# A change to a kernel

A Trainium2 kernel in raw Bass. Each change is traced through the code before it is run; then its result is given, and at the end why.

## The inputs

From the reference program:

~~~python
kernel_name = 'mk_conv_attn_hybrid_d2_conv_nhwc256_r4_748602'
~~~

The reference program's inputs, by name, type and shape:

~~~text
x: float32 [8, 16, 16, 64]
L0_conv_om_kernel: float32 [3, 3, 64, 27]
L0_conv_om_bias: float32 [27]
L0_conv_kernel: float32 [576, 64]
L0_conv_bias: float32 [1, 1, 1, 64]
L1_attn_ln_gamma: float32 [64]
L1_attn_ln_beta: float32 [64]
L1_attn_f_in_proj_w: float32 [256, 64]
L1_attn_f_conv_w: float32 [128, 1, 4]
L1_attn_f_conv_b: float32 [128]
L1_attn_f_x_proj_w: float32 [48, 128]
L1_attn_f_dt_proj_w: float32 [128, 16]
L1_attn_f_dt_proj_b: float32 [128]
L1_attn_f_A_log: float32 [128, 16]
L1_attn_f_D: float32 [128]
L1_attn_f_out_proj_w: float32 [64, 128]
L1_attn_b_in_proj_w: float32 [256, 64]
L1_attn_b_conv_w: float32 [128, 1, 4]
L1_attn_b_conv_b: float32 [128]
L1_attn_b_x_proj_w: float32 [48, 128]
L1_attn_b_dt_proj_w: float32 [128, 16]
L1_attn_b_dt_proj_b: float32 [128]
L1_attn_b_A_log: float32 [128, 16]
L1_attn_b_D: float32 [128]
L1_attn_b_out_proj_w: float32 [64, 128]
L1_ffn_W_gat: float32 [64, 16]
L1_ffn_att_src: float32 [4, 4]
L1_ffn_att_dst: float32 [4, 4]
L1_ffn_b_gat: float32 [16]
L1_ffn_ln_gamma: float32 [16]
L1_ffn_ln_beta: float32 [16]
L1_ffn_W1: float32 [4, 64, 128]
L1_ffn_b1: float32 [4, 128]
L1_ffn_W2: float32 [4, 128, 64]
L1_ffn_b2: float32 [4, 64]
L1_ffn_edge_index: int32 [2, 262144]
~~~

## The kernel

This version passes the check below. Parts that the changes do not touch are left out, as marked.

~~~python
from contextlib import ExitStack
import concourse.bass as bass
from concourse import mybir
P = 128
BATCH, HEIGHT, WIDTH, C = 8, 16, 16, 64
SEQ = HEIGHT * WIDTH
T = BATCH * SEQ
NT = T // P
K2 = 9
OM = 3 * K2
OMW = 32
DI, DS, DTR, TAPS = 128, 16, 16, 4
SEQP = SEQ + 2 * (TAPS - 1)
HALF = T // 2
# ... lines 15 to 32 left out
TPQ = NT // OMQ
DVE_TAPS = [5, 4] + [3] * (NT - 2)
NPO = T // P
W_AT = (0, 14, 28, 42, W)
WCH = len(W_AT) - 1
COUNT_AT, BASE_AT, TABLE_AT = (4, 7), 9, 13
HATS_AT = (2, 5, 8)
WC_MAX = max(b - a for a, b in zip(W_AT, W_AT[1:]))
POOL_NODES = 5
EARLY, MIDDLE = 2, 5
HEADS, EXP = 4, 4
HE = HEADS * EXP
ROW = HE + HEADS
# ... lines 46 to 51 stand in the diff
LW = 32
# ... lines 53 to 58 stand in the diff
F32 = mybir.dt.float32
BF16 = mybir.dt.bfloat16
I32 = mybir.dt.int32
# ... lines 62 to 67 stand in the diff
    def __call__(self, ins):
        self.go(ins)
        self.wait()
    def go(self, ins):
        self.n += 1
        ins.then_inc(self.sem, 1)
    def wait(self):
        self.eng.wait_ge(self.sem, self.n)
def program(nc, a, out):
    with ExitStack() as ctx:
        def sb(name, shape, dt=F32):
            return ctx.enter_context(nc.sbuf_tensor(name, shape, dt))
        def sem(name):
            return ctx.enter_context(nc.semaphore(name))
        ps = ctx.enter_context(nc.psum_tensor("ps", [P, 8, 512], F32))
        def banks(lo, n, parts=P):
            return ps[0:parts, lo:lo + n, :].rearrange("p b n -> p (b n)")
        class Arena:
            def __init__(self, name, words):
                self.mem, self.words, self.top = sb(name, [P, words]), words, 0
            def __call__(self, n, dt=F32, parts=P):
                lo, words = self.top, n if dt != BF16 else (n + 1) // 2
                self.top += words
                assert self.top <= self.words, self.top
                v = self.mem[0:parts, lo:lo + words]
                return v if dt == F32 else v.bitcast(dt)
        ident = sb("ident", [P, P])
# ... lines 95 to 104 left out
        sel = sb("sel", [96, 32], BF16)
# ... lines 106 to 115 left out
        xp_w = [sb(f"xp_w{d}", [P, 96]) for d in range(2)]
# ... lines 117 to 119 left out
        neg_a = [sb(f"neg_a{d}", [P, DS]) for d in range(2)]
# ... lines 121 to 141 left out
        hi_b = sb("hi_b", [P, LIST], BF16)
        lo_b = sb("lo_b", [P, LIST], BF16)
        key_i = sb("key_i", [P, CAP], I32)
        int_a = sb("int_a", [P, 3, CAP], I32)
        owner = sb("owner", [P, CAP])
        owner_b = sb("owner_b", [P, CAP], BF16)
        same = sb("same", [P, CAP])
        run = sb("run", [P, CAP])
        slot = sb("slot", [P, CAP])
        dig = sb("dig", [P, 2, CAP])
        base_b = sb("base_b", [P, P], BF16)
        ell = sb("ell", [P, 2, W])
        ell_i = sb("ell_i", [P, 3, W], I32)
# ... lines 155 to 160 stand in the diff
        nleft = sb("nleft", [P, 2])
        nleft_i = sb("nleft_i", [1, 2], I32)
        hrow = sb("hrow", [P, NPO, ROW])
        adst = sb("adst", [P, HEADS, NPO])
        atmp = sb("atmp", [P, NPO, HE])
        last = sb("last", [P, ROW])
        amax = sb("amax", [P, HEADS, NPO])
        mx = sb("mx", [P, HEADS, NPO])
        mcur = sb("mcur", [P, HEADS, NPO])
        den = sb("den", [P, HEADS, NPO])
        acc = sb("acc", [P, HEADS, EXP, NPO])
        g1 = sb("g1", [P, HEADS, NPO])
        g2 = sb("g2", [P, HEADS, NPO])
# ... lines 174 to 191 left out
        ar = Arena("arena", 26800)
# ... lines 193 to 195 left out
        s_t = [ar(2 * K2 * P).rearrange("p (n q) -> p n q", n=2 * K2) for _ in range(2)]
        xk = [ar(2 * K2 * C).rearrange("p (t n) -> p t n", t=2) for _ in range(2)]
        wy = ar(NT * K2 * HEIGHT).rearrange("p (t k y) -> p t k y", t=NT, k=K2)
        wy_end = ar.top
        ar.top = 0
# ... lines 201 to 206 left out
        assert ar.top <= (HI + LO) * HCH // 2
        ar.top = 0
        third, fourth = ar(QUARTER), ar(QUARTER)
        code, code_src, code_lo, code_hi = (ar(LIST, I32) for _ in range(4))
        counted = ar(LIST)
        ar.top = 0
# ... lines 213 to 217 left out
        assert ar.top <= (HI + LO) * HCH // 2
        ar.top = wy_end
        cw_b = [ar(TAPS * DI).rearrange("p (k c) -> p k c", k=TAPS) for _ in range(2)]
        om_t = s_t[1].rearrange("p n q -> p (n q)")[:, 0:TPQ * P]
        ar.top = 0
        xnt = ar(BATCH * SEQP).rearrange("p (b s) -> p b s", b=BATCH)
        x0_at = ar.top
        xs, zs, dtv, uu = ([ar(T)] for _ in range(4))
        bc3 = [ar(T, BF16) for _ in range(2)]
        wg_t = xs[0][0:HE, 0:2 * C]
        loop_at = ar.top
        da = [ar(HALF) for _ in range(2)]
        hh = [ar(HALF) for _ in range(2)]
        gg = [ar(HALF) for _ in range(2)]
        x1_at = ar.top
        for x in (xs, zs, dtv, uu):
            x.append(ar(T))
        ar.top = loop_at
        sp_ln = [ar(T)]
# ... lines 237 to 242 stand in the diff
        hid = [ar(HID * 8) for _ in range(2)]
        assert ar.top <= x0_at + 2 * T
        ar.top = x0_at + 2 * T
        a_e, b_e = (ar(HEADS * NPO * W).rearrange("p (h j w) -> p h j w", h=HEADS, j=NPO) for _ in range(2))
        eo = ar(NPO // 2 * EXP * C).rearrange("p (j e c) -> p j e c", j=NPO // 2, e=EXP)
        assert ar.top <= x1_at
        diff_t = b_e.rearrange("p h j w -> p (h j w)")[:, 0:T // 2]
        left_p = b_e.rearrange("p h j w -> p (h j w)")[:, 0:EXP * NPO * LW].rearrange("p (x j w) -> p x j w", x=EXP, j=NPO)
        ar.top = x1_at
        left_w = ar(HEADS * NPO * LW).rearrange("p (h j w) -> p h j w", h=HEADS, j=NPO)
        assert ar.top <= x1_at + T
        e_c = left_w.rearrange("p h j w -> p (h j w)")
        def chunk_products(wc):
            return prod[:, 0:HE * NPO * wc].rearrange("p (h x j w) -> p h x j w", h=HEADS, x=EXP, j=NPO)
        def chunk_exp(wc):
            return banks(2, 2)[:, 0:HEADS * NPO * wc].rearrange("p (h j w) -> p h j w", h=HEADS, j=NPO)
# ... lines 259 to 262 left out
        ar.top = x1_at + T
        prod = ar(HE * NPO * WC_MAX)
        ar.top = x1_at + 2 * T
# ... lines 266 to 269 left out
        cmp1, cmp2 = (ar(NPO * EXP * EXP).rearrange("p (j a b) -> p j a b", j=NPO, a=EXP) for _ in range(2))
        br = Arena("arena2", 10528)
        xpad = br(BATCH * (HEIGHT + 2) * (WIDTH + 2)).rearrange("p (b y x) -> p b y x", b=BATCH, x=WIDTH + 2)
        xc = br(T, parts=C).rearrange("p (b q) -> p b q", b=BATCH)
        wx = br(NT * K2 * WIDTH).rearrange("p (t k x) -> p t k x", t=NT, k=K2)
        xn2 = wx.rearrange("p t k x -> p (t k x)")[:, 0:NT * 2 * C].rearrange("p (t r c) -> p t r c", t=NT, r=2)
        s2_at = br.top
        s_buf.append(br(K2 * SEQ).rearrange("p (k y x) -> p k y x", k=K2, x=WIDTH))
        s_rows = [b.rearrange("p k y x -> p k (y x)") for b in s_buf]
        br.top = 0
        own_end = CAP * P // 2
        br.top = s2_at - 512
        sp_ln.append(br(T))
        sp_c.append(br(T))
        assert br.top <= br.words
        br.top = 0
        cs = [br(HALF) for _ in range(2)]
        bx = br(HALF)
        assert br.top <= own_end
        br.top = 0
        b2_rest = br(EXP * C, parts=64)
        b2_part = br(EXP * C, BF16, parts=96)
        br.top = own_end
        resb = br(NPO * C).rearrange("p (j c) -> p j c", j=NPO)
        nb = br(W * ROW).rearrange("p (w r) -> p w r", w=W)
        res_t = nb.rearrange("p w r -> p (w r)")[:, 0:NPO // 2 * P].rearrange("p (a q) -> p a q", q=P)
        cs.append(br(NPO * C))
# ... lines 297 to 302 stand in the diff
        row_d = nc.dram_tensor("state_rows", [2, 2 * DS, T], F32).ap()
        left_d = nc.dram_tensor("left_scratch", [1, P * (ROW + 1)], F32).ap()
        names = """x_in xb_ready edge_in wconv_in gb_in wmamba_in cw_in wffn_in att_in pool_step xdup_in ident_ready const_ready dve_step act_step
            xt_ready stats_ready pair_ready var_ready std_ready gn_ready xhat_ready xhat2_ready xc_ready
            ompad_ready omt_psum omt_ready om_ready om_read off_ready abs_step wx_ready
            hat_ready s_ready s2_ready st_psum st_ready xk_psum xk_ready conv_out t1_ready
            onehot_ready onehot_used hist_ready hist_out hist_back
            ln_var ln_std res_ready res_out res_back xn_ready xn2_ready xnt_psum xnt_ready taps_ready
# ... lines 311 to 317 stand in the diff
        s = {n: sem(n) for n in names}
        block = ctx.enter_context(nc.Block())
        PRE = ("f_", "b_")
        edge_v = a["edges"].rearrange("r (p e) -> r p e", p=P)
        @block.sync
        def _(sp):
            x_tiles = a["x"].rearrange("(t p) c -> p t c", p=P)
            for r in range(2):
                sp.dma_start(x_dup[:, :, r, :], x_tiles).then_inc(s["xdup_in"], 16)
            om_k = a["om_kernel"].rearrange("(y x) c n -> x c y n", x=3)
            for r in range(2):
                sp.dma_start(w_om2[C * r:C * r + C, :, 0:OM], om_k[r]).then_inc(s["wconv_in"], 16)
            sp.dma_start(w_om1[:, :, 0:OM], om_k[2]).then_inc(s["wconv_in"], 16)
            sp.dma_start(b_om[:], a["om_bias"].to_broadcast([P, OM])).then_inc(s["wconv_in"], 16)
            sp.dma_start(w_cv[:], a["kernel"].rearrange("(k c) n -> c k n", c=C)).then_inc(s["wconv_in"], 16)
            sp.dma_start(b_cv[:], a["bias"].to_broadcast([P, C])).then_inc(s["wconv_in"], 16)
# ... lines 334 to 336 left out
            for d, pre in enumerate(PRE):
                sp.dma_start(cw_b[d], a[pre + "conv_w"].to_broadcast([P, TAPS * DI])
# ... lines 339 to 341 left out
            for d, pre in enumerate(PRE):
                sp.dma_start(vec[d][:], a[pre + "vec"]).then_inc(s["wmamba_in"], 16)
                sp.dma_start(xd_w[d][:], a[pre + "xd_w"]).then_inc(s["wmamba_in"], 16)
                for r in range(3):
                    sp.dma_start(xp_w[d][:, 32 * r:32 * r + 32], a[pre + "xp_w"][:, DTR:DTR + 2 * DS]).then_inc(s["wmamba_in"], 16)
# ... lines 347 to 356 left out
            sp.dma_start(b2[:], a["b2"].to_broadcast([96, EXP * C])).then_inc(s["wffn_in"], 16)
            sp.dma_start(att[:].rearrange("p a n -> p (a n)"), a["att"].to_broadcast([P, 2 * HE])).then_inc(s["att_in"], 16)
            sp.dma_start(rows16[:].rearrange("p a n -> p (a n)"), a["rows16"].to_broadcast([P, 3 * HE])).then_inc(s["att_in"], 16)
# ... lines 360 to 363 left out
                sp.wait_ge(s["res_ready"], g + 1)
                sp.dma_start(res_d.rearrange("(t p) c -> p t c", p=P)[:, TPQ * g:TPQ * g + TPQ], x_tok[:, TPQ * g:TPQ * g + TPQ]).then_inc(s["res_out"], 16)
            sp.wait_ge(s["res_out"], 16 * (NT // TPQ))
            sp.wait_ge(s["xn_ready"], NT // TPQ)
            sp.dma_start(resb, res_d.rearrange("(p j) c -> p j c", p=P)).then_inc(s["res_back"], 16)
            sp.wait_ge(s["hist_ready"], 1)
            sp.dma_start(cnt_d.rearrange("g (h l) -> (g h) l", l=LO), hist_s[:]).then_inc(s["hist_out"], 16)
            sp.wait_ge(s["hist_out"], 16)
            sp.dma_start(cnt4[:], cnt_d.rearrange("g (p j) -> p g j", p=P)).then_inc(s["hist_back"], 16)
            def row_of(n, i0):
                d, c0 = n // (2 * DS), (n // DS) % 2 * HALF
                return row_d[d, i0:i0 + 1, c0:c0 + HALF].to_broadcast([P, HALF])
# ... lines 376 to 382 stand in the diff
                    sp.wait_ge(s["g_ready"], n - GROUP + 3)
                sp.dma_start(cs[n % GROUP], row_of(n, DS + n % DS)).then_inc(s[f"c_in{n % GROUP}"], 16)
            for d in range(2):
                sp.wait_ge(s["rows_kept"], 2 * d + 2)
                sp.dma_start(row_d[d], state_rows).then_inc(s["rows_out"], 16)
                sp.wait_ge(s["rows_out"], 16 * d + 16)
                if d == 0:
                    b_row(0)
                    for n in (0, 1, 3):
                        c_row(n)
            sp.wait_ge(s["dt_ready"], 2)
# ... lines 394 to 401 stand in the diff
            sp.dma_start(last[:], tab_d[LAST:T, :].to_broadcast([P, ROW])).then_inc(s["last_in"], 16)
            out_v = out.rearrange("(p j) c -> p j c", p=P)
            sp.wait_ge(s["late_ready"], 1)
            sp.dma_start(out_v[:, NPO // 2:NPO], t2[:, NPO // 2:NPO]).then_inc(s["out_done"], 16)
            sp.wait_ge(s["out2_ready"], 1)
            sp.dma_start(out_v[:, 0:POOL_NODES], t2[:, 0:POOL_NODES]).then_inc(s["out_done"], 16)
            sp.wait_ge(s["out_ready"], 1)
            sp.dma_start(out_v[:, POOL_NODES:NPO // 2], t2[:, POOL_NODES:NPO // 2]).then_inc(s["out_done"], 16)
            sp.wait_ge(s["out_done"], 48)
        @block.gpsimd
        def _(g):
            k = Link(g, s["pool_step"])
            k(g.memset(ident[:], 0.0))
            k(g.affine_select(out=ident[:], in_=ident[:], compare_op=ALU.not_equal, fill=1.0, base=0,
# ... lines 416 to 437 left out
            k(g.memset(sel[:], 0.0))
            for part in range(3):
                k(g.affine_select(out=sel[:], in_=sel[:], compare_op=ALU.not_equal, fill=1.0, base=-32 * part,
# ... lines 441 to 451 left out
            def tap_weights(d):
                for r in range(2):
                    rr, tap = slice(C * r, C * r + C), (r if d == 0 else 1 - r)
                    g.tensor_tensor(w_tap[d][rr], in_w[d][rr, 0:DI].unsqueeze(1).to_broadcast([C, TAPS // 2, DI]), cw_b[d][rr, tap:TAPS:2, :],
# ... lines 456 to 459 left out
            g.tensor_tensor(x_tok[:], x_tok[:], b_cv[:].unsqueeze(1).to_broadcast([P, NT, C]), ALU.add).then_inc(s["xb_ready"], 1)
            for i in range(NT):
# ... lines 462 to 465 left out
                kk, nk = slice(DVE_TAPS[i], K2), K2 - DVE_TAPS[i]
                g.tensor_tensor(s_buf[i % 2][:, kk], wy[:, i, kk].unsqueeze(3).to_broadcast([P, nk, HEIGHT, WIDTH]),
                                wx[:, i, kk].unsqueeze(2).to_broadcast([P, nk, HEIGHT, WIDTH]), ALU.mult).then_inc(s["s2_ready"], 1)
                if i == 3:
                    g.wait_ge(s["const_ready"], 1)
                    g.wait_ge(s["cw_in"], 96)
                    tap_weights(0)
                elif i == 5:
                    tap_weights(1)
                elif i == 7:
                    g.wait_ge(s["wmamba_in"], WMAMBA)
                    for d in range(2):
# ... lines 478 to 484 stand in the diff
                g.wait_ge(s["scan_ready"], n + 3)
                g.wait_ge(s[f"c_in{n % GROUP}"], 16 * (n // GROUP) + 16)
                g.wait_ge(s["g_used"], n + 1)
                g.tensor_tensor(gg[n % 2], hh[n % 2], cs[n % GROUP], ALU.mult).then_inc(s["g_ready"], 1)
            for d in range(2):
                g.wait_ge(s["mid_ready"], d + 1)
                g.tensor_tensor(bc3[d][0:32, :], r1[0:32, :], bc3[d][0:32, :], ALU.subtract).then_inc(s["bc_ready"], 1)
                g.wait_ge(s["dt_ready"], d + 1)
                g.tensor_tensor(uu[d], dtv[d], xs[d], ALU.mult).then_inc(s["uu_ready"], 1)
                if d == 0:
                    g.wait_ge(s["uu_ready"], 1)
                    own_b(0)
            g.wait_ge(s["bc_ready"], 2)
            g.wait_ge(s["uu_ready"], 2)
# ... lines 499 to 506 stand in the diff
            with g.If(rounds > 0):
                g.wait_ge(s["tab_out"], 16)
                with g.Fori(0, rounds) as r:
                    with g.Fori(0, 8) as c:
                        n = r * 8 + c
                        g.wait_ge(s["left_idx_ready"], n + 1)
                        g.wait_ge(s["pause_step"], n * 3 + 1)
                        g.tensor_tensor(pause[:, 0:1], pause[:, 2:3], pause[:, 2:3], ALU.add).then_inc(s["pause_step"], 1)
                        g.indirect_dma_start(out=left_row[:, 0:ROW], out_offset=None, in_=tab_d,
                                             in_offset=bass.IndirectOffsetOnAxis(ap=left_idx[:, 0:1], axis=0)).then_inc(s["left_row_in"], 16)
                        g.wait_ge(s["left_row_in"], n * 16 + 16)
                        g.wait_ge(s["pause_step"], n * 3 + 2)
# ... lines 519 to 523 left out
                        g.dma_start(left_all.rearrange("p e r -> p (e r)"), left_d.to_broadcast([P, P * (ROW + 1)])).then_inc(s["left_in"], 16)
# ... lines 525 to 534 left out
            k(g.tensor_tensor(ev, ev, gate[:, jj].rearrange("p j e -> p (j e)").unsqueeze(2).to_broadcast([P, POOL_NODES * EXP, C]), ALU.mult))
# ... lines 536 to 539 left out
        def _(pe):
            pe.wait_ge(s["ident_ready"], 1)
            pe.wait_ge(s["xdup_in"], 32)
            for i in range(NT):
                m = pe.transpose(ps[:, i // 4, (i % 4) * P:(i % 4) * P + P], x_dup[:, i].rearrange("p r c -> p (r c)"), ident[:])
# ... lines 545 to 564 left out
            def om_turn():
                pe.wait_ge(s["omt_ready"], 1)
                for i in range(TPQ):
                    m = pe.transpose(ps[:, 5, P * i:P * i + P], om_t[:, P * i:P * i + P], ident[:])
# ... lines 569 to 609 left out
            def stream(n, bank, c0=0):
                for _ in range(n):
                    pe.matmul(ps[:, bank, c0:512], tri[:], iota_n[:, c0 // 4:].unsqueeze(1).to_broadcast([P, 4, P - c0 // 4]), start=True, stop=True)
# ... lines 613 to 615 left out
            for n in range(4):
                xk_part(n)
                if n >= 2:
                    stream(XK_STREAM[n - 2], 4)
            for i in range(NT):
                pe.wait_ge(s["s_ready"], i + 1)
                pe.wait_ge(s["s2_ready"], i + 1)
                for q in range(3):
# ... lines 624 to 626 left out
                    for v in range(6):
                        t = 6 * q + v
                        m = pe.transpose(ps[:, 2 * (n % 2) + v // 4, (v % 4) * P:(v % 4) * P + P],
                                         s_rows[i % 2][:, t // 2, (t % 2) * P:(t % 2) * P + P], ident[:])
# ... lines 631 to 640 left out
                elif i == NT - 1:
# ... lines 642 to 651 left out
                if i in COUNT_AT:
                    hist_chunk(COUNT_AT.index(i))
                elif i == BASE_AT:
                    owners_before()
                elif i == TABLE_AT:
# ... lines 657 to 659 left out
            pe.wait_ge(s["ell_read"], 1)
            pe.transpose(ps[0:1, 4, 3 * P:4 * P], nleft[:, 0:1], ident[:]).then_inc(s["left_psum"], 1)
            for i in range(NT):
                if i == NT - TPQ:
                    stream(LN_STREAM, 3)
                if i in (0, NT - TPQ):
                    pe.wait_ge(s["xn2_ready"], 1 + (i > 0))
                m = pe.transpose(ps[:, i // 4, (i % 4) * P:(i % 4) * P + P], xn2[:, i].rearrange("p r c -> p (r c)"), ident[:])
# ... lines 668 to 673 left out
            stream(COPY_STREAM, 5)
            pe.wait_ge(s["xnt_ready"], 4)
            pe.wait_ge(s["taps_ready"], 4)
            def project_x(d):
                for hf in range(2):
# ... lines 679 to 686 left out
                    if d == 0 and hf == 0:
                        pe.wait_ge(s["res_back"], 16)
                        pe.wait_ge(s["left_known"], 1)
                        for a2 in range(NPO // 2):
                            m = pe.transpose(ps[:, 4 + a2 // 4, P * (a2 % 4):P * (a2 % 4) + P],
                                             resb[:, 2 * a2:2 * a2 + 2, :].rearrange("p j c -> p (j c)"), ident[:])
                        m.then_inc(s["rest_t_psum"], 1)
            def project_z(d):
                for hf in range(2):
# ... lines 696 to 703 left out
                    m.then_inc(s["z_psum"], 1)
            def project_bc_dt(d):
                for hf in range(2):
# ... lines 707 to 712 left out
                    for q in (2 * hf, 2 * hf + 1):
                        m = pe.matmul(ps[0:96, 4 - 4 * d + q, :], xp_w[d][:], xs[d][:, 512 * q:512 * q + 512], start=True, stop=True)
                    m.then_inc(s["dbc_psum"], 1)
                for hf in range(2):
                    for q in (2 * hf, 2 * hf + 1):
                        m = pe.matmul(ps[:, 4 * d + q, :], dt_w[d][:], xs[d][:, 512 * q:512 * q + 512], start=True, stop=True)
                    m.then_inc(s["dt_psum"], 1)
            project_x(0)
            pe.wait_ge(s["dtw_ready"], 2)
            project_bc_dt(0)
            project_x(1)
            project_bc_dt(1)
            project_z(0)
            project_z(1)
            def rows(n):
# ... lines 728 to 736 stand in the diff
                else:
                    pe.wait_ge(s["g_ready"], n + 3)
                for q in range(2):
                    m = pe.matmul(ps[:, 4 + q, :], ident[:], gg[n % 2][:, 512 * q:512 * q + 512], start=False, stop=True, skip_group_check=True)
                m.then_inc(s["g_used"], 1)
            def skip_path(blk):
                d, c0 = blk // 2, (blk % 2) * HALF
                for q in range(2):
                    pe.matmul(ps[:, 4 + q, :], diag_d[d][:], xs[d][:, c0 + 512 * q:c0 + 512 * q + 512], start=True, stop=True)
            def token_out(j, parts=slice(0, P)):
                j0, j1, bank = J_BANK[J_GROUP[j]]
                return ps[parts, bank, FOLD * (j - j0):FOLD * (j - j0) + FOLD]
            def out_rest(j):
                j0, j1, bank = J_BANK[J_GROUP[j]]
                pe.matmul(ps[:, bank, FOLD * (j - j0):FOLD * (j - j0) + 2 * FOLD], res_t[:, j // 2, :], fold, start=(j == j0), stop=True,
                          skip_group_check=True)
            def out_forward(j):
                pe.matmul(token_out(j), zs[0][:, j:T:NPO], o_w[0][:], start=False, stop=True, skip_group_check=True)
            def out_backward(j, half):
                at = slice(C * half, C * half + C)
                return pe.matmul(token_out(j, at), zs[1][:, HALF * half + j:HALF * half + HALF:NPO], o_w[1][:], start=False, stop=True,
                                 tile_position=(0, C * half), skip_group_check=True)
            early = J_BANK[2][0]
# ... lines 760 to 767 stand in the diff
            pe.wait_ge(s["rest_t_ready"], 1)
            for n in range(STATES):
# ... lines 770 to 784 stand in the diff
                        out_rest(j)
                    out_forward(j)
                elif blk == 3 and i >= 4:
                    out_backward(i - 4, 0)
            add_state(STATES - 3)
            pe.wait_ge(s["scan_ready"], STATES + 1)
            for j in range(early, NPO):
                if j % 2 == 0:
                    out_rest(j)
                out_forward(j)
            add_state(STATES - 2)
            add_state(STATES - 1)
            for j in range(early, NPO):
                out_backward(j, 0)
            pe.wait_ge(s["yg_ready"], 4)
            for grp in range(3):
                for j in range(J_BANK[grp][0], J_BANK[grp][1]):
                    m = out_backward(j, 1)
                m.then_inc(s["t2_psum"], 1)
            stream(STATS_STREAM, 6)
            for jp in range(NPO // 2):
                if jp % 4 == 0:
                    pe.wait_ge(s["v_ready"], 8 + 8 * (jp // 4))
                m = pe.transpose(ps[:, 6 + jp // 4, (jp % 4) * P:(jp % 4) * P + P], v_tok[:, 2 * jp:2 * jp + 2, :].rearrange("p j c -> p (j c)"), ident[:])
                if jp % 4 == 3:
                    m.then_inc(s["vt_psum"], 1)
            def expert_bias(h):
                if h:
                    pe.wait_ge(s["eo_read"], 2)
                for bank in (0, 1, 4, 5):
                    pe.matmul(ps[:, bank, :], sel[:, 0:1].to_broadcast([96, P]), b2_part.unsqueeze(1).to_broadcast([96, 2, EXP * C]),
# ... lines 816 to 842 left out
        def _(act):
# ... lines 844 to 849 left out
            for b in range(BATCH):
                f(xpad[C:P, b, 1:1 + HEIGHT, 0:WIDTH], ps[C:P, b // 2, (b % 2) * SEQ:(b % 2) * SEQ + SEQ].rearrange("p (y x) -> p y x", x=WIDTH),
                  ACT.Identity, scale=gnv[C:P, 1, b:b + 1], bias=gnv[C:P, 2, b:b + 1]).then_inc(s["xhat2_ready"], 1)
            act.wait_ge(s["xhat_ready"], BATCH)
            f(xc.rearrange("p b (y x) -> p b y x", x=WIDTH), xpad[0:C, :, 1:1 + HEIGHT, 1:1 + WIDTH], ACT.Copy).then_inc(s["xc_ready"], 1)
            f(pause[:, 3:4], ident[:, 0:1], ACT.Sigmoid)
            act.wait_ge(s["omt_psum"], 1)
            f(om_t, ps[:, 4, :], ACT.Copy).then_inc(s["omt_ready"], 1)
            def hats(q):
# ... lines 859 to 863 left out
                f(wx[:, ii], wx[:, ii], ACT.Relu, scale=-1.0, bias=1.0)
                act.wait_ge(s["abs_step"], 2 * q + 2)
                f(wy[:, ii], wy[:, ii], ACT.Relu, scale=-1.0, bias=1.0)
                f(msk[:, ii], om[:, ii, 2 * K2:OM], ACT.Sigmoid).then_inc(s["hat_ready"], 1)
            def xk_copy(n):
# ... lines 869 to 872 left out
                f(xk[b % 2][:, tau, 288 * hf:288 * hf + 288], ps[:, 7, 0:288], ACT.Copy).then_inc(s["xk_ready"], 1)
# ... lines 874 to 881 left out
            for i in range(NT):
                if i >= 2:
                    act.wait_ge(s["conv_out"], i - 1)
                for q in range(3):
                    n = 3 * i + q
                    act.wait_ge(s["st_psum"], n + 1)
                    f(s_t[i % 2][:, 6 * q:6 * q + 6, :].rearrange("p n q -> p (n q)"), banks(2 * (n % 2), 2)[:, 0:6 * P], ACT.Copy).then_inc(s["st_ready"], 1)
                    if q == 1 and i < NT - 2:
                        xk_copy(4 + 2 * i)
                if i in HATS_AT:
                    hats(HATS_AT.index(i) + 1)
                if i == NT - 2:
                    act.wait_ge(s["fold_psum"], 2)
                    f(wg_t, ps[0:HE, 7, 0:2 * C], ACT.Copy).then_inc(s["fold_ready"], 1)
                    for r in range(2):
                        rr, at = slice(C * r, C * r + C), FOLD * r + C
                        f(fold[rr, at:at + HE], ps[rr, 7, 192:192 + HE], ACT.Copy).then_inc(s["fold_ready"], 1)
# ... lines 899 to 902 left out
                if i == NT - 2:
                    act.wait_ge(s["fold_psum"], 3)
                    for r in range(2):
                        rr, at = slice(C * r, C * r + C), FOLD * r + C + HE
                        f(fold[rr, at:at + HEADS], ps[rr, 7, 192 + HE:192 + ROW], ACT.Copy).then_inc(s["fold_ready"], 1)
                elif i == NT - 1:
                    act.wait_ge(s["fold_psum"], 5)
                    for d in range(2):
                        f(o_w[d][:, C:FOLD], ps[:, 7, 256 + 32 * d:256 + 32 * d + ROW], ACT.Copy).then_inc(s["fold_ready"], 1)
# ... lines 912 to 914 left out
            for part in range(2):
                sl = slice(0, NT - TPQ) if part == 0 else slice(NT - TPQ, NT)
                act.wait_ge(s["xn_ready"], 3 + part)
                f(xn2[:, sl, 0, :], x_tok[:, sl], ACT.Copy)
                f(xn2[:, sl, 1, :], x_tok[:, sl], ACT.Copy).then_inc(s["xn2_ready"], 1)
# ... lines 920 to 923 left out
            act.wait_ge(s["da_zero"], 1)
            for part in range(2):
                act.wait_ge(s["xnt_psum"], part + 1)
                bb = slice(0, 6) if part == 0 else slice(6, 8)
                for r in range(2):
                    rr = slice(C * r, C * r + C)
                    f(xnt[rr, bb, TAPS - 1 - r:TAPS - 1 - r + SEQ], ps[rr, 3 * part:3 + part, :].rearrange("p b n -> p (b n)").rearrange("p (b s) -> p b s", s=SEQ),
                      ACT.Identity, scale=gb[rr, 0:1], bias=gb[rr, 1:2]).then_inc(s["xnt_ready"], 1)
# ... lines 932 to 934 left out
            for d in range(2):
                act.wait_ge(s["nega_ready"], d + 1)
                f(neg_a[d][:], neg_a[d][:], ACT.Copy, scale=-1.0).then_inc(s["nega_ready"], 1)
            for d in range(2):
                act.wait_ge(s["dtw_psum"], 2)
                f(dt_w[d][:], ps[:, 7, DI * d:DI * d + DI], ACT.Copy).then_inc(s["dtw_ready"], 1)
            cols = [slice(HALF * hf, HALF * hf + HALF) for hf in range(2)]
            def silu_z(d):
                for hf in range(2):
                    act.wait_ge(s["z_psum"], 2 * d + hf + 1)
                    f(zs[d][:, cols[hf]], banks(4 * d + 2 * hf, 2), ACT.Silu).then_inc(s["z_ready"], 1)
            for d in range(2):
                for hf in range(2):
                    act.wait_ge(s["xs_psum"], 2 * d + hf + 1)
                    f(xs[d][:, cols[hf]], banks(4 * d + 2 * hf, 2), ACT.Silu, bias=vec[d][:, 0:1]).then_inc(s["xs_ready"], 1)
                    if d == 0 and hf == 0:
                        act.wait_ge(s["look_read"], 1)
                        act.wait_ge(s["rest_t_psum"], 1)
                        f(res_t.rearrange("p a q -> p (a q)"), banks(4, 2), ACT.Copy).then_inc(s["rest_t_ready"], 1)
                for hf in range(2):
                    act.wait_ge(s["dbc_psum"], 2 * d + hf + 1)
                    f(bc3[d][0:96, cols[hf]], banks(4 - 4 * d + 2 * hf, 2, 96), ACT.Copy).then_inc(s["hi_ready"], 1)
                for hf in range(2):
                    act.wait_ge(s["dt_psum"], 2 * d + hf + 1)
                    if d == 0:
                        f(dtv[d][:, cols[hf]], banks(2 * hf, 2), ACT.Relu, bias=vec[d][:, 1:2]).then_inc(s["sp_relu"], 1)
                    f(uu[d][:, cols[hf]], banks(4 * d + 2 * hf, 2), ACT.Abs, bias=vec[d][:, 1:2]).then_inc(s["sp_abs"], 1)
                act.wait_ge(s["sp_abs"], 2 * d + 2)
                f(uu[d], uu[d], ACT.Exp, scale=-1.0).then_inc(s["sp_exp"], 1)
                act.wait_ge(s["sp_exp"], d + 1)
# ... lines 965 to 983 stand in the diff
            for q in range(2):
                act.wait_ge(s["vt_psum"], q + 1)
                f(vt[:, 512 * q:512 * q + 512], ps[:, 6 + q, :], ACT.Copy).then_inc(s["vt_ready"], 1)
            def hidden(n):
                h, e = n // EXP, n % EXP
                act.wait_ge(s["hid_psum"], n + 1)
                if n >= 2:
                    act.wait_ge(s["eo_psum"], n - 1)
                f(hid[n % 2], banks(6, 2), ACT.Gelu, bias=b1[:, e:e + 1]).then_inc(s["hid_ready"], 1)
                if e == 0 and h:
                    experts_read()
            def experts_read():
                act.wait_ge(s["eo_psum"], EXP)
                for hf in range(2):
                    j0 = 4 * hf
                    f(eo[:, j0:j0 + 4].rearrange("p j e c -> p (j e c)"), banks(4 * hf, 2), ACT.Copy).then_inc(s["eo_read"], 1)
# ... lines 1000 to 1026 left out
        def _(v):
            k = Link(v, s["dve_step"])
            def bc(ap, axis, n):
                shape = list(ap.unsqueeze(axis).shape)
                shape[axis] = n
                return ap.unsqueeze(axis).to_broadcast(shape)
            tt, ts, stt = v.tensor_tensor, v.tensor_scalar, v.scalar_tensor_tensor
            v.sem_inc(s["g_ready"], 2)
            v.sem_inc(s["g_used"], 2)
            v.sem_inc(s["scan_ready"], 2)
# ... lines 1037 to 1083 left out
            def read_om():
                v.wait_ge(s["om_ready"], 1)
                tt(om[:].rearrange("p (q i) n -> p i q n", q=OMQ), ps[:, 5, :].rearrange("p (i q n) -> p i q n", i=TPQ, q=OMQ)[:, :, :, 0:OM],
                   b_om[:].unsqueeze(1).unsqueeze(1).to_broadcast([P, TPQ, OMQ, OM]), ALU.add).then_inc(s["om_read"], 1)
# ... lines 1088 to 1211 left out
            def slots():
# ... lines 1213 to 1215 left out
                v.sem_inc(s["look_read"], 1)
# ... lines 1217 to 1225 left out
            def slot_list():
                v.wait_ge(s["ell_psum"], 1)
                v.tensor_copy(ell[:].rearrange("p h w -> p (h w)"), ps[:, 4, 2 * P:2 * P + 2 * W]).then_inc(s["ell_read"], 1)
                v.wait_ge(s["ell_read"], 1)
# ... lines 1230 to 1243 left out
            def ahead(i):
                if i == 7:
                    edge_digits()
                elif i == 10:
                    owner_rows()
                elif i == 12:
# ... lines 1250 to 1253 left out
            def behind(i):
# ... lines 1255 to 1257 left out
                elif i == 3:
# ... lines 1259 to 1261 left out
                elif i == 4:
                    onehots(0, 3)
                elif i == 5:
                    for r in range(4):
                        extract(r)
                elif i == 6:
# ... lines 1268 to 1270 left out
                elif i == 7:
                    ln_first(0)
                    onehots(1, 0)
                elif i == 8:
                    for part in range(1, 4):
                        onehots(1, part)
                elif i == 9:
                    ln_second(0)
                    offsets(3)
                elif i == 10:
                    ln_end(0)
                elif i == 11:
                    ln_first(1)
                elif i == 12:
                    slots()
                elif i == 13:
                    ln_second(1)
                    payload()
                elif i == 14:
                    left_over()
                elif i == 15:
# ... lines 1292 to 1309 left out
            for r in range(2):
# ... lines 1311 to 1313 left out
                if r:
                    m.then_inc(s["da_zero"], 1)
# ... lines 1316 to 1324 left out
            def rests(d):
                for hf in range(2):
                    cols = slice(HALF * hf, HALF * hf + HALF)
                    v.wait_ge(s["hi_ready"], 2 * d + hf + 1)
                    if d and hf == 0:
                        v.wait_ge(s["rows_out"], 16)
                    v.tensor_copy(state_rows[:, cols], ps[C:C + 2 * DS, 4 - 4 * d + 2 * hf:6 - 4 * d + 2 * hf, :].rearrange("p b n -> p (b n)")).then_inc(s["rows_kept"], 1)
                    tt(r1[:, cols], banks(4 - 4 * d + 2 * hf, 2, 64), bc3[d][0:64, cols], ALU.subtract).then_inc(s["rest_ready"], 1)
                v.wait_ge(s["rest_ready"], 2 * d + 2)
                v.tensor_copy(bc3[d][0:64, :], r1).then_inc(s["mid_ready"], 1)
            def softplus_low(d):
                v.wait_ge(s["sp_exp"], d + 1)
                k(ts(sp_c[d], uu[d], 1.0, 1.0, ALU.add, ALU.subtract))
                k(tt(sp_c[d], uu[d], sp_c[d], ALU.subtract))
            def softplus_sum(d):
# ... lines 1340 to 1342 left out
                tt(dtv[d], dtv[d], sp_c[d], ALU.add).then_inc(s["dt_ready"], 1)
            rests(0)
            softplus_low(0)
            softplus_sum(0)
            v.wait_ge(s["bc_ready"], 1)
            rests(1)
            for hf in range(2):
                cols = slice(HALF * hf, HALF * hf + HALF)
                v.wait_ge(s["sp_abs"], 2 + hf + 1)
                ts(dtv[1][:, cols], banks(4 + 2 * hf, 2), vec[1][:, 1:2], 0.0, ALU.add, ALU.max).then_inc(s["sp_relu"], 1)
            softplus_low(1)
            softplus_sum(1)
            def no_decay(d):
                first = 0 if d == 0 else SEQ - 1
# ... lines 1357 to 1374 stand in the diff
                v.tensor_tensor_scan(o, x0, x1, 0.0, ALU.mult, ALU.add).then_inc(s["scan_ready"], 1)
            def gated(blk):
                d, c0 = blk // 2, (blk % 2) * HALF
                v.wait_ge(s["g_used"], 16 * blk + 18)
                tt(zs[d][:, c0:c0 + HALF], zs[d][:, c0:c0 + HALF], banks(4, 2), ALU.mult).then_inc(s["yg_ready"], 1)
            v.wait_ge(s["dt_ready"], 2)
            v.wait_ge(s["uu_ready"], 1)
            no_decay(0)
            for n in range(STATES):
                if n == 2 * DS:
                    v.wait_ge(s["uu_ready"], 2)
                    v.wait_ge(s["scan_ready"], n + 2)
                    no_decay(1)
                scan_state(n)
                if n % DS == 1 and n > DS:
                    gated(n // DS - 1)
            v.wait_ge(s["scan_ready"], STATES + 2)
            v.wait_ge(s["c_in3"], 16 * (STATES // GROUP))
            v.wait_ge(s["g_used"], STATES)
            tt(gg[1], hh[1], cs[GROUP - 1], ALU.mult).then_inc(s["last_ready"], 1)
# ... lines 1395 to 1400 left out
            def tokens(grp):
                j0, j1, bank = J_BANK[grp]
                return ps[:, bank, 0:FOLD * (j1 - j0)].rearrange("p (j n) -> p j n", n=FOLD)
            for grp, (j0, j1, bank) in enumerate(J_BANK):
                v.wait_ge(s["t2_psum"], grp + 1)
                for j in range(j0, j1):
                    v.bn_stats(out=st16[:, j, :], in_=tokens(grp)[:, j - j0, 0:C]).then_inc(s["stats2"], 1)
# ... lines 1408 to 1414 left out
            for grp, (j0, j1, bank) in enumerate(J_BANK):
                tt(hrow[:, j0:j1, :], tokens(grp)[:, :, C:FOLD], bc(lns[:, 5, j0:j1], 2, ROW), ALU.mult).then_inc(s["h_ready"], 1)
            for grp, (j0, j1, bank) in enumerate(J_BANK):
                for j in range(j0, j1):
                    ts(v_tok[:, j, :], tokens(grp)[:, j - j0, 0:C], mv16[:, j, 0:1], lns[:, 5, j:j + 1], ALU.subtract, ALU.mult).then_inc(s["v_ready"], 1)
            for grp, (j0, j1, bank) in enumerate(J_BANK):
                v.tensor_copy(t2[:, j0:j1, :], tokens(grp)[:, :, 0:C]).then_inc(s["t2_ready"], 1)
# ... lines 1422 to 1459 left out
            def left_edges(n, c, at):
# ... lines 1461 to 1501 left out
                assert done[0] == LEFT_COLUMN, done[0]
# ... lines 1503 to 1583 left out
INS = ["x", "att_blk", "om_kernel", "om_bias", "kernel", "bias", "edges", "ln_gb", "w_gat", "att", "rows16", "w1", "b1", "w2", "b2"] + [
    p + n for p in ("f_", "b_") for n in ("in_w", "conv_w", "vec", "xp_w", "xd_w", "dp_w", "a_log", "o_w", "o_wt")]
def laid_out(x, **w):
# ... lines 1587 to 1603 left out
    for p in ("f_", "b_"):
# ... lines 1605 to 1609 left out
        r[p + "xp_w"] = c(m("x_proj_w").T)
# ... lines 1611 to 1627 left out
~~~

## The check

Each version is built for the chip and then run in the instruction-level simulator with its race detector on. The run must end, and the outputs must be finite and agree with the reference within bounds. A version can fail by a data race, a semaphore race, a deadlock, NaN or inf, wrong values, a read of memory that it has not written, or a refusal by the build. The simulator fills memory that was never written with NaN and refuses most reads of bytes that still belong to an earlier tile. The race detector takes semaphore waits and drains, with what follows from them, as order. Queue order serves between TensorE's matmuls and transposes, except in the row-tile case below; on another engine it does not order a compute instruction's write after an earlier compute instruction's read, whatever the distance. It also counts as data races, when nothing orders them, two engines on one PSUM bank and 32-partition quadrant, reads included; two matmuls from different row tiles of one tiling mode into one bank and quadrant; and two Pool instructions in which different Q7 cores both read or both write the same 16 partitions, the cores being counted from each operand's start partition. A wait on an engine's compute instruction covers its earlier compute instructions. Most reads of SBUF or PSUM bytes last written under another tensor's name are refused, padding included.

## Change 1, to the kernel above

~~~diff
--- before.py
+++ after.py
@@ -46,6 +46,7 @@
 FOLD = C + ROW
 JB = 6
 J_BANK = ((0, 6, 2), (6, 12, 3), (12, 16, 0))
+TURN_U_AT = (DS // 2, DS + DS // 4 + 1, DS + DS // 2 + 1)
 J_GROUP = [0] * 6 + [1] * 6 + [2] * 4
 WMAMBA = 2 * 8 * 16
 HID = 2 * C
@@ -53,6 +54,8 @@
 BIG = 1.0e30
 GROUP = 4
 STATES = 4 * DS
+TURN = 8
+TURNED = TURN // 2 - 1
 XK_STREAM, LN_STREAM, COPY_STREAM, Z_STREAM, STATS_STREAM = (24, 20), 26, 10, 12, 14
 LEFT_COLUMN = 9 + (P // LW) * 33
 LEFT_ROUND = 4 + 8 * LEFT_COLUMN
@@ -62,6 +65,8 @@
 ALU = mybir.AluOpType
 ACT = mybir.ActivationFunctionType
 AX = mybir.AxisListType.X
+def turned(n):
+    return n // TURN * TURNED + n % TURN // 2
 class Link:
     def __init__(self, eng, sem):
         self.eng, self.sem, self.n = eng, sem, 0
@@ -155,6 +160,7 @@
         src_idx = sb("src_idx", [P, W], I32)
         jslot = sb("jslot", [P, 2, W])
         pen = sb("pen", [P, NPO, W])
+        b_col = [sb(f"b_col{d}", [P, NT, DS]) for d in range(2)]
         hist_s = sb("hist_s", [P, LO])
         cnt4 = sb("cnt4", [P, 4, NPO])
         cnt = sb("cnt", [P, NPO])
@@ -237,6 +243,7 @@
         sp_c = [ar(T)]
         r1 = ar(T, parts=64)
         state_rows = ar.mem[C:C + 2 * DS, ar.top - T:ar.top]
+        u_tok = [ar.mem[:, HALF * e:HALF * e + HALF] for e in range(2)]
         ar.top = 0
         vt = ar(T // 2)
         v_tok, d_tok = (ar(NT * C).rearrange("p (t c) -> p t c", t=NT) for _ in range(2))
@@ -297,6 +304,10 @@
         t2 = cs[2].rearrange("p (j c) -> p j c", j=NPO)
         cs.append(sb("cs3", [P, HALF])[:])
         nb_t = br(ROW * WC_MAX)
+        ub = [br(HALF) for _ in range(2)]
+        u_tok.append(br(HALF))
+        u_tok.append(u_tok[0])
+        assert br.top <= br.words
         res_d = nc.dram_tensor("res_scratch", [T, C], F32).ap()
         tab_d = nc.dram_tensor("node_rows", [T, ROW], F32).ap()
         cnt_d = nc.dram_tensor("hist_scratch", [4, T], F32).ap()
@@ -311,7 +322,7 @@
             xs_psum xs_ready z_psum z_ready dbc_psum hi_ready rest_ready mid_ready bc_ready dt_psum
             dtw_psum dtw_ready sp_relu sp_abs sp_exp sp_ln dt_ready uu_ready nega_ready diag_ready
             own_ready base_psum base_read pay_ready ell_psum idx_ready left_psum left_count left_known
-            ell_read look_read rows_kept rows_out c_in0 c_in1 c_in2 c_in3 bx_in b_psum b_made bx_ready bx_put da_ready scan_ready last_ready g_ready g_used da_zero yg_ready
+            ell_read look_read rows_kept rows_out c_in0 c_in1 c_in2 c_in3 bx_in b_psum b_made bt_psum bt_ready ut_psum ut_ready ub_ready ub_put bx_ready bx_put da_ready scan_ready last_ready g_ready g_used da_zero yg_ready
             fold_in fold_const fold_psum fold_ready rest_t_psum rest_t_ready b2_ready t2_psum stats2 t2_ready v_ready vt_psum vt_ready h_psum h_ready tab_out last_in nb_in0 nb_in1 nb_in2 nb_in3 e_in exp_ready
             hid_psum hid_ready eo_psum eo_read gate_ready
             left_step pause_step left_idx_ready left_row_in left_out left_in left_e left_exp late_ready out_ready out2_ready out_done""".split()
@@ -376,7 +387,7 @@
             def b_row(grp):
                 if grp:
                     sp.wait_ge(s["bx_put"], grp)
-                n = GROUP * grp + GROUP - 1
+                n = TURN * grp + TURN - 1
                 sp.dma_start(bx, row_of(n, n % DS)).then_inc(s["bx_in"], 16)
             def c_row(n):
                 if n >= GROUP:
@@ -394,8 +405,8 @@
             c_row(2)
             for n in range(GROUP, STATES):
                 c_row(n)
-                if n % GROUP == 0:
-                    b_row(n // GROUP)
+                if n % TURN == 0:
+                    b_row(n // TURN)
             sp.wait_ge(s["h_ready"], 3)
             sp.dma_start(tab_d.rearrange("(p j) r -> p j r", p=P), hrow[:]).then_inc(s["tab_out"], 16)
             sp.wait_ge(s["tab_out"], 16)
@@ -478,7 +489,8 @@
                         g.tensor_tensor(diag_d[d][:], ident[:], vec[d][:, 2:3].to_broadcast([P, P]), ALU.mult).then_inc(s["diag_ready"], 1)
                         g.wait_ge(s["diag_ready"], d + 1)
             def own_b(grp):
-                d, c0 = grp // (2 * GROUP), grp // GROUP % 2 * HALF
+                n = TURN * grp
+                d, c0 = n // (2 * DS), n // DS % 2 * HALF
                 g.wait_ge(s["bx_in"], 16 * grp + 16)
                 g.tensor_tensor(bx, uu[d][:, c0:c0 + HALF], bx, ALU.mult).then_inc(s["bx_ready"], 1)
             def with_c(n):
@@ -499,8 +511,8 @@
             g.wait_ge(s["rows_out"], 32)
             for n in range(STATES - 1):
                 with_c(n)
-                if n % GROUP == GROUP - 1:
-                    own_b(n // GROUP + 1)
+                if n % TURN == TURN - 1:
+                    own_b(n // TURN + 1)
             g.sem_inc(s["pause_step"], 1)
             g.wait_ge(s["left_known"], 1)
             rounds = g.value_load(nleft_i[0:1, 0:1], min_val=0, max_val=EPP)
@@ -728,9 +740,26 @@
                 d, hf = n // (2 * DS), n // DS % 2
                 pe.wait_ge(s["scan_ready"], n + 1)
                 for q in range(2):
-                    m = pe.matmul(ps[:, 6 * (n % 2) + q, :], sel[:, n % DS:n % DS + 1].to_broadcast([96, P]),
+                    m = pe.matmul(ps[:, q, :], sel[:, n % DS:n % DS + 1].to_broadcast([96, P]),
                                   bc3[d][0:96, hf * HALF + 512 * q:hf * HALF + 512 * q + 512], start=True, stop=True)
                 m.then_inc(s["b_psum"], 1)
+            def b_columns(d, bank):
+                for t in range(NT):
+                    m = pe.matmul(ps[:, bank, DS * t:DS * t + DS], xs[d][:, P * t:P * t + P], xp_w[d][:, 0:DS], start=True, stop=True)
+                m.then_inc(s["bt_psum"], 1)
+            def turn_u(blk):
+                d, c0 = blk // 2, (blk % 2) * HALF
+                pe.wait_ge(s["uu_ready"], d + 1)
+                for q in range(HALF // P):
+                    m = pe.transpose(ps[:, 2 + q // 4, P * (q % 4):P * (q % 4) + P], uu[d][:, c0 + P * q:c0 + P * q + P], ident[:])
+                m.then_inc(s["ut_psum"], 1)
+            def turn_back(n):
+                a = turned(n)
+                pe.wait_ge(s["ub_ready"], a + 1)
+                pe.wait_ge(s["scan_ready"], n + 1)
+                for q in range(HALF // P):
+                    m = pe.transpose(ps[:, 6 + q // 4, P * (q % 4):P * (q % 4) + P], ub[a % 2][:, P * q:P * q + P], ident[:])
+                m.then_inc(s["ub_put"], 1)
             def add_state(n):
                 if n == STATES - 1:
                     pe.wait_ge(s["last_ready"], 1)
@@ -760,8 +789,10 @@
             pe.wait_ge(s["bc_ready"], 1)
             pe.wait_ge(s["z_ready"], 1)
             rows(0)
+            pe.wait_ge(s["z_ready"], 2)
+            turn_u(0)
             pe.wait_ge(s["z_ready"], 3)
-            stream(Z_STREAM, 4)
+            b_columns(0, 4)
             pe.wait_ge(s["z_ready"], 4)
             pe.wait_ge(s["rest_ready"], 4)
             pe.wait_ge(s["diag_ready"], 2)
@@ -770,15 +801,28 @@
                 blk, i = n // DS, n % DS
                 if n == 2 * DS:
                     pe.wait_ge(s["bc_ready"], 2)
-                if n and n % GROUP < GROUP - 1:
+                    pe.wait_ge(s["ut_ready"], 4)
+                if n and n % 2 == 0:
                     rows(n)
-                if n == 1:
+                elif n % TURN < TURN - 1 and n:
+                    turn_back(n)
+                if n == 0:
+                    pe.wait_ge(s["bt_ready"], 1)
                     skip_path(0)
                 elif i == 3 and blk:
                     pe.wait_ge(s["yg_ready"], blk)
                     skip_path(blk)
                 if n >= 3:
                     add_state(n - 3)
+                if n in TURN_U_AT:
+                    b = TURN_U_AT.index(n) + 1
+                    pe.wait_ge(s["ut_ready"], b)
+                    turn_u(b)
+                    if b == 1:
+                        pe.wait_ge(s["ut_ready"], 2)
+                        b_columns(1, 2)
+                elif n == DS + 4:
+                    pe.wait_ge(s["bt_ready"], 2)
                 if blk == 2 and i >= 4:
                     j = i - 4
                     if j % 2 == 0:
@@ -965,19 +1009,48 @@
                 f(sp_ln[d], uu[d], ACT.Ln, bias=1.0).then_inc(s["sp_ln"], 1)
             silu_z(0)
             silu_z(1)
+            def u_copy(blk):
+                act.wait_ge(s["ut_psum"], blk + 1)
+                if blk < 2:
+                    act.wait_ge(s["z_psum"], 4)
+                else:
+                    act.wait_ge(s["ub_put"], (blk - 2) * TURNED * 2 + TURNED * 2 if blk == 3 else 1)
+                f(u_tok[blk], banks(2, 2), ACT.Copy).then_inc(s["ut_ready"], 1)
+            def with_b(n):
+                blk, a = n // DS, turned(n)
+                if a >= 2:
+                    act.wait_ge(s["ub_put"], a - 1)
+                act.wait_ge(s["ut_ready"], blk + 1)
+                act.wait_ge(s["bt_ready"], blk // 2 + 1)
+                for q in range(HALF // P):
+                    m = f(ub[a % 2][:, P * q:P * q + P], u_tok[blk][:, P * q:P * q + P], ACT.Copy,
+                          scale=b_col[blk // 2][:, (blk % 2) * (HALF // P) + q, n % DS:n % DS + 1])
+                m.then_inc(s["ub_ready"], 1)
             act.wait_ge(s["nega_ready"], 4)
             for n in range(STATES):
                 d, c0, lo = n // (2 * DS), n // DS % 2 * HALF, 1 - n // (2 * DS)
                 if n % (2 * DS) == 0:
                     act.wait_ge(s["dt_ready"], d + 1)
                     act.wait_ge(s["da_zero"], 2 + d)
+                if n == 0:
+                    u_copy(0)
+                    act.wait_ge(s["bt_psum"], 1)
+                    f(b_col[0][:].rearrange("p t n -> p (t n)"), ps[:, 4, 0:NT * DS], ACT.Copy).then_inc(s["bt_ready"], 1)
                 act.wait_ge(s["scan_ready"], n + 1)
                 f(da[n % 2].rearrange("p (b s) -> p b s", s=SEQ)[:, :, lo:lo + SEQ - 1],
                   dtv[d][:, c0:c0 + HALF].rearrange("p (b s) -> p b s", s=SEQ)[:, :, lo:lo + SEQ - 1], ACT.Exp,
                   scale=neg_a[d][:, n % DS:n % DS + 1]).then_inc(s["da_ready"], 1)
-                if n % GROUP == GROUP - 1:
-                    act.wait_ge(s["bx_ready"], n // GROUP + 1)
+                if n % TURN == TURN - 1:
+                    act.wait_ge(s["bx_ready"], n // TURN + 1)
                     f(banks(6, 2), bx, ACT.Copy).then_inc(s["bx_put"], 1)
+                if n in TURN_U_AT:
+                    u_copy(TURN_U_AT.index(n) + 1)
+                    if n == TURN_U_AT[0]:
+                        act.wait_ge(s["bt_psum"], 2)
+                        f(b_col[1][:].rearrange("p t n -> p (t n)"), ps[:, 2, 0:NT * DS], ACT.Copy).then_inc(s["bt_ready"], 1)
+                m = 1 if n == 0 else n + 2
+                if m % 2 and m % TURN < TURN - 1 and m < STATES:
+                    with_b(m)
             f(pause[:, 3:4], ident[:, 0:1], ACT.Sqrt)
             act.wait_ge(s["ln_var"], 9)
             f(lns[:, 4, :], lns[:, 3, :], ACT.Sqrt).then_inc(s["ln_std"], 1)
@@ -1357,18 +1430,19 @@
                 k(v.memset(da[0].rearrange("p (b s) -> p b s", s=SEQ)[:, :, first:first + 1], 0.0))
                 v.memset(da[1].rearrange("p (b s) -> p b s", s=SEQ)[:, :, first:first + 1], 0.0).then_inc(s["da_zero"], 1)
             def scan_state(n):
-                d, c0, grp, e = n // (2 * DS), n // DS % 2 * HALF, n // GROUP, n % 2
+                d, c0, e = n // (2 * DS), n // DS % 2 * HALF, n % 2
                 b = banks(6 * e, 2)
-                if n % GROUP < GROUP - 1:
-                    made = grp * (GROUP - 1) + n % GROUP + 1
-                    v.wait_ge(s["b_psum"], made)
+                if e == 0:
+                    v.wait_ge(s["b_psum"], n // 2 + 1)
                     tt(b, uu[d][:, c0:c0 + HALF], b, ALU.mult).then_inc(s["b_made"], 1)
                 v.wait_ge(s["da_ready"], n + 1)
                 v.wait_ge(s["g_ready"], n + 1)
-                if n % GROUP < GROUP - 1:
-                    v.wait_ge(s["b_made"], made)
+                if e == 0:
+                    v.wait_ge(s["b_made"], n // 2 + 1)
+                elif n % TURN < TURN - 1:
+                    v.wait_ge(s["ub_put"], turned(n) + 1)
                 else:
-                    v.wait_ge(s["bx_put"], grp + 1)
+                    v.wait_ge(s["bx_put"], n // TURN + 1)
                 o, x0, x1 = hh[e], da[e], b
                 if d:
                     o, x0, x1 = o[:, ::-1], x0[:, ::-1], x1[:, ::-1]
~~~

### Trace

1. The hunks, in order.
- New constants: `TURN_U_AT`, `TURN = 8`, `TURNED = TURN // 2 - 1`, and the function `turned(n)`.
- New buffers: `b_col[d]`; `u_tok[0..1]` over arena words 0..2047; `ub[0..1]` and `u_tok[2]` in arena2; `u_tok[3]` aliasing `u_tok[0]`.
- New semaphores: bt_psum, bt_ready, ut_psum, ut_ready, ub_ready, ub_put.
- SP: B rows are fetched by DMA once per 8 states instead of once per 4.
- Pool: `own_b` runs once per 8 states.
- PE: `rows` goes always to banks 0 and 1; `b_columns` to bank 4 or 2; `turn_u` to banks 2 and 3; `turn_back` to banks 6 and 7. The Z stream is removed and `skip_path(0)` moves to n = 0.
- ACT: `u_copy`, `with_b`, and the copies into `b_col`.
- DVE: `scan_state` multiplies only for even n, and otherwise waits ub_put or bx_put.

2. Constants with numbers. DS = 16, so STATES = 64 and `TURN_U_AT` = (8, 16+4+1, 16+8+1) = (8, 21, 25). TURNED = 3. `turned` gives 1→0, 3→1, 5→2, 9→3, 11→4, 13→5, 17→6, 19→7, 21→8, 25→9, 27→10, 29→11. States 7, 15, 23, ... take the DMA row instead.

3. Are the new words free when first written? `u_tok[0..1]` lie over `xnt`, which holds 8*262 = 2096 words. PE reads `xnt` in the projections, and `u_copy` for blk < 2 has `act.wait_ge(s["z_psum"], 4)`, after the last projection. `ub` may overlap `sp_ln[1]` and `sp_c[1]`, which start at word 6944-512 = 6432. ACT's n = 0 waits da_zero 2, whose second increment is in `no_decay(0)`, after DVE's `v.wait_ge(s["dt_ready"], 2)`; softplus of d = 1 is over by then. CAP and W stand in lines left out, so the arena2 total cannot be formed.

4. PSUM at the start. `rows(0)` fills banks 0,1 after z_ready 1, `turn_u(0)` banks 2,3 after z_ready 2, and `b_columns(0, 4)` bank 4 after z_ready 3. Silu reads these pairs in that order, so each is free. `skip_path(0)` overwrites bank 4 after `pe.wait_ge(s["bt_ready"], 1)`, so the ACT read is ordered. Each `b_columns` matmul has start=True with 16 own columns and no accumulation; clearing the bank's bits, which the Trainium skill's PSUM page says spares the data, does no harm.

5. Operands and arithmetic. `b_columns` gives [tokens, 16] from `xs` and the B columns of `xp_w`. The copy's scale is a [P, 1] slice at tile (blk%2)*8+q and column n%16. Transposing `ub` back gives channels by tokens, which is u*B. ScalarE may read PSUM and write SBUF. The values match the product that the DVE made before.

6. First trips of the scan. scan_ready starts at 2, so after scan n it is n+3. `rows(2)` waits 3, meaning scan 0 is done with banks 0,1. `turn_back(1)` waits ub_ready 1 and scan_ready 2, and z_ready 4 has freed banks 6,7. ACT issues `with_b(1)` in trip 0 and `with_b(3)` in trip 1 (m = n + 2). `ub` is reused for a = 2 after ub_put 1, so PE's read of a = 0 is finished. At n = 7 ACT waits scan_ready 8 (scan 5 finished) and then copies `bx` into banks 6,7. `turn_back(9)` waits scan_ready 10, which is scan 7. These close.

7. Trip n = 8. PE waits ut_ready 1, runs `turn_u(1)`, waits ut_ready 2, then runs `b_columns(1, 2)`. ACT at 8 waits ut_psum 2, copies, then waits bt_psum 2. PE needs nothing from ACT beyond ut_ready 2 there, and ACT needs only scan 6 to arrive. No cycle. `turn_u(2)` at 21 writes bank 2 after PE's `bt_ready` 2 wait at n = 20. `u_copy(2)` waits ub_put 1, long met, and writes fresh words.

8. Trip n = 25, `u_copy(3)`. It overwrites `u_tok[0]`, and queue order on ACT does not order that write after the earlier reads, so a wait is needed. The line is `act.wait_ge(s["ub_put"], (blk - 2) * TURNED * 2 + TURNED * 2 if blk == 3 else 1)`. The conditional binds last, so for blk = 3 the value is 1*3*2 + 3*2 = 12. Can ub_put be 12 at that place in ACT's stream?

9. The only increment of ub_put is in `turn_back`, one per call, each behind `pe.wait_ge(s["ub_ready"], a + 1)`. The twelfth is a = 11, state 29, and needs `with_b(29)`. ACT issues `with_b(m)` at trip m - 2, so `with_b(29)` is in trip 27. Before `u_copy(3)` in trip 25, ACT has issued those for m = 1, 3, 5, 9, 11, 13, 17, 19, 21, 25, the last in trip 23. That is ten. `with_b(27)` stands after `u_copy(3)` within trip 25.

10. So ub_ready stops at 10, and ub_put can reach at most 10. ACT waits for 12 and never reaches the eleventh or twelfth `with_b`. PE stops in `turn_back(27)` at ub_ready 11, DVE stops in scan 26 or 27, and SP and Pool stop behind them. Could another engine raise ub_put? No: the DVE's initial `sem_inc` lines printed name g_ready, g_used and scan_ready, and bx_put is a separate semaphore. The reads of `u_tok[0]` end at a = 5, so 6 would have covered the reuse; 12 counts block 1 too, while block 1 is only partly past its middle.

11. Remaining places. `b_row(grp)` at n = 8·grp waits bx_put grp, set by ACT at state 8·grp-1, and Pool's `own_b` follows `with_c` of the same state; nothing there cycles. DVE's bx_put count n//8+1 matches the ACT copies.

12. Weighing: the ACT wait at n = 25 holds on every schedule, since it depends on counts alone. No race, unwritten read or illegal operand was found before it; the arena2 space total stays unformed. The forecast is that the run stops there with ACT, PE and DVE waiting on one another.

Verdict before the run: it deadlocks (chance of passing: 3 in 100).

### Result

The version deadlocked.

~~~text
DeadlockException: Deadlock detected!
simulate(): machine quiescent with 6 timeline(s) still parked — deadlock:
  Core 0: ACT waits for PE, PE waits for ACT.
  The program has branches, so an instruction said to be still to come may never run.
  Core 0: ACT is stuck at I-3930 (Activation, kernel.py:1018): ub_put (Sem201) is 10 and must be >= 12. PE I-2897 (Matmult, kernel.py:761) would add 1, but comes 8 instructions after I-2889, where PE is stuck; 13 more instructions would add to it.
  Core 0: PE is stuck at I-2889 (EventSemaphore, just before kernel.py:761): ub_ready (Sem200) is 10 and must be >= 11. ACT I-3941 (Activation, kernel.py:1026) would add 1, but comes 9 instructions after I-3930, where ACT is stuck; 13 more instructions would add to it.
  Core 0: SP is stuck at I-184 (DMACopy, kernel.py:395): g_ready (Sem207) is 28 and must be >= 29. PL I-516 (TensorTensor, kernel.py:500) would add 1, but comes 1 instruction after I-515, where PL is stuck; 36 more instructions would add to it.
  Core 0: PL is stuck at I-515 (EventSemaphore, just before kernel.py:500): scan_ready (Sem205) is 28 and must be >= 29. DVE I-5132 (TensorScalarPtr, kernel.py:1449) would add 1, but comes 1 instruction after I-5131, where DVE is stuck; 37 more instructions would add to it.
  Core 0: DVE is stuck at I-5131 (EventSemaphore, just before kernel.py:1449): da_ready (Sem204) is 26 and must be >= 27. ACT I-3943 (Activation, kernel.py:1040) would add 1, but comes 10 instructions after I-3930, where ACT is stuck; 37 more instructions would add to it.
~~~

## Trying a fix

Steps 8 to 10 found this fault. ACT I-3930 is `u_copy(3)`, asking `ub_put` for 12 while it is 10; PE I-2889 is `turn_back(27)`, asking `ub_ready` for 11, whose `with_b(27)` follows that wait. A repair must ask only for the six turns that used `u_tok[0]`.

~~~diff
--- before.py
+++ after.py
@@ -1015,5 +1015,5 @@
                     act.wait_ge(s["z_psum"], 4)
                 else:
-                    act.wait_ge(s["ub_put"], (blk - 2) * TURNED * 2 + TURNED * 2 if blk == 3 else 1)
+                    act.wait_ge(s["ub_put"], TURNED * 2 if blk == 3 else 1)
                 f(u_tok[blk], banks(2, 2), ACT.Copy).then_inc(s["ut_ready"], 1)
             def with_b(n):
~~~

Block 0 reads `u_tok[0]` for a = 0 to 5, and `ub_put` 6 follows `ub_ready` 6, so 6 orders every such read before the overwrite. By trip 25 that count is reachable from `with_b` calls already issued. `ut_ready` 4 then frees banks 2 and 3 before state 32. The remaining risk is a second fault in the later blocks or in omitted arena2 users; the printed waits there close. Chance of passing: 88 in 100.

The patched version passed the check.

The pass confirms that the patch cures the fault with 6 in place of 12 and gives up nothing of the change; it was not run on a chip. The sentence "A repair must ask only for the six turns" above is too strong: `ut_psum` 4 comes after `ub_ready` 10, and `with_b(25)` has waited for `ub_put` 8, so the read order stands without this wait. It is redundant but harmless.

## Why change 1 failed

The deciding rule comes from the code: a wait cannot exceed what the increments that do not depend on it can supply. Before the change ACT had no such wait: of each eight states, PE and DVE made the products of the second and sixth (n % 8 of 1 and 5) from `rows`, and that of the fourth (n % 8 of 3) was made by Pool in `own_b` and only copied to PSUM by ACT.

A chip would hang too: the counts hold on any timing, and the Trainium skill's hang page names unsatisfiable semaphore waits as a cause.

The trace in hindsight. Steps 8 to 10 decided it: the wait value, the list of ten `with_b` calls and the stop of PE at `turn_back(27)` all recount correctly. Only step 8's "so a wait is needed" says too much there: the write needs an order, but the waits on `ut_psum` 4 and in `with_b(25)` already give it. Step 5's "the product that the DVE made before" is wrong for the states with n % 8 of 3, whose product Pool made; the value meant, u times B, is the same.

Step 10 left "scan 26 or 27" open. DVE's missing `da_ready` increment fixes it at scan 26. Its remark that 6 would have covered the reuse holds, and the patched version passed with that count.

Step 3 left the arena2 total unformed because `CAP` and `W` are not printed; the program was built and ran, so the space assertion held. The first `da_zero` increment stands next to left-out lines. The pass of the patched version supports the closings in steps 4 to 7 and 11 as far as the simulator goes.

To carry over. When a software-pipelined loop gains a wait before a buffer is reused, count the increments that can come without anything behind that wait, and never require more than that. Where no other wait orders the reuse, require at least what the last reader of the old contents needs.
